# A change to a kernel

A Trainium2 kernel in raw Bass. Each change is traced through the code before it is run; then its result is given, and at the end why.

## The inputs

From the reference program:

~~~python
kernel_name = 'mk_perceiver_d1_seqx_r4_3e5853'
~~~

The reference program's inputs, by name, type and shape:

~~~text
x: float32 [16, 64, 256]
ctx_1024: float32 [16, 256, 256]
mask_BxS2_bk0: bool [16, 256]
L0_xattn_Wq: float32 [256, 256]
L0_xattn_Wkv: float32 [256, 512]
L0_xattn_Wproj: float32 [256, 256]
L0_xattn_bproj: float32 [256]
L0_attn_norm_w: float32 [256]
L0_attn_norm_b: float32 [256]
L0_attn_in_proj_w: float32 [1024, 256]
L0_attn_conv_w: float32 [512, 1, 4]
L0_attn_conv_b: float32 [512]
L0_attn_x_proj_w: float32 [33, 512]
L0_attn_dt_w: float32 [512, 1]
L0_attn_dt_b: float32 [512]
L0_attn_A_log: float32 [512, 16]
L0_attn_D_skip: float32 [512]
L0_attn_out_proj_w: float32 [256, 512]
L0_ffn_w_gate: float32 [1024, 256]
L0_ffn_w_up: float32 [1024, 256]
L0_ffn_w_down: float32 [256, 1024]
~~~

## The kernel

This version passes the check below. Parts that the changes do not touch are left out, as marked.

~~~python
from contextlib import ExitStack
import concourse.bass as bass
from concourse import mybir
ALU = mybir.AluOpType
ACT = mybir.ActivationFunctionType
AX = mybir.AxisListType.X
F32 = mybir.dt.float32
BF16 = mybir.dt.bfloat16
U8 = mybir.dt.uint8
P = 128
B, L, D = 16, 64, 256
LK = 256
H, HD = 16, 16
KD = D // P
NT = B * L // P
TK = 2 * LK
UNITS = 8
DI, DS, DC = 512, 16, 4
NC = DI // P
TG = 512
NG = B * L // TG
SG = TG // L
FI = 1024
NFI = FI // P
# ... lines 25 to 28 left out
VEC_CONVW, VEC_CONVB, VEC_DTW, VEC_DTB, VEC_D, VEC_ALOG, VEC_NW, VEC_NB = 0, 16, 20, 24, 28, 32, 96, 98
NVEC = 100
CON_ID, CON_PAR, CON_M64 = 0, 128, 130
NROWS = DS + 1
NCON = CON_M64 + L
B_ROW = 96
NH, GT = 2, TG // P
HN = DS // NH
# ... lines 37 to 43 stand in the diff
LAG_INVERT, LAG_COPY_ODD, LAG_COPY_EVEN = 1, 3, 3
PE_KEYS0, PE_KEYS1, PE_QUERIES_IN, PE_QUERIES, PE_VALS0 = 0, 2, 2, 3, 4
PE_VALS1, PE_PROJECT, PE_SCAN_IN = 5, 3, 6
# ... lines 47 to 51 left out
class Tile:
    def __init__(self, i, c):
        self.i, self.c, self.par = i, c, c % 2
        self.t = i * 2 + c
        self.half = i + c // 2
    def step(self, n):
        return Tile(self.i, self.c + n)
def build(nc, x, ctx_t, mask, wq, wkv, wproj, bproj, vecs, cons, win, wall, wout, wg, wu, wd, out):
    with ExitStack() as ctx:
        def sb(name, shape, dt=F32):
            return ctx.enter_context(nc.sbuf_tensor(name, shape, dt))
        from_one = {e: [] for e in (PE, ACTE, DVE, POOL, SP)}
        def sem(name, by=None):
            s = ctx.enter_context(nc.semaphore(name))
            if by is not None:
                from_one[by].append(s)
            return s
        con = sb("con", [P, NCON])
        vec = sb("vec", [P, NVEC])
        ident = con[:, CON_ID:CON_ID + P]
# ... lines 72 to 75 left out
        xnt = sb("xnt", [P, KD, NT * P])
# ... lines 77 to 90 left out
        a_neg = sb("a_neg", [P, NC, DS])
        zst = sb("zst", [P, NG, GT, DI])
        xc = sb("xc", [P, RING_X, TG])
        delta = sb("delta", [P, RING_X, TG])
        u_sb = sb("u_sb", [P, 2, TG])
        ones = u_sb[:, 0, 0:P]
        yz = sb("yz", [P, 2, TG])
        bsb = yz[:, 1]
        o_even = yz[:, 0, 0:D].rearrange("p (g q) -> p g q", g=4)
        att = yz[:, 0, D:2 * D].rearrange("p (g q) -> p g q", g=4)
        dtb = sb("dtb", [P, TG])
        bounce = nc.dram_tensor("bounce", (NG, NROWS, TG), F32).ap()
        bt = sb("bt", [P, GT, NH, HN])
        wgq = sb("wgq", [P, KD, FI], BF16)
        wuq = sb("wuq", [P, KD, FI], BF16)
        wdq = sb("wdq", [P, NFI, D], BF16)
# ... lines 107 to 113 stand in the diff
        sm = first_use(3072, 4096).rearrange("p (a n) -> p a n", a=UNITS)
        kt_sb = first_use(7168, 2048).rearrange("p (a k n) -> p a k n", a=2, k=KD)
        v_sb = first_use(9216, 2048).rearrange("p (a b k d) -> p a b k d", a=2, b=2, k=2)
# ... lines 117 to 124 left out
        xn1t = first_use(25344, 256).rearrange("p (k t) -> p k t", k=KD)
        wproj_sb = first_use(25600, 512).rearrange("p (k n) -> p k n", k=KD)
        bproj_sb = first_use(26112, 256)
# ... lines 128 to 137 stand in the diff
        f_s = [sb(f"f_s{t}", [P, 16]) for t in range(NT)]
        f_sg = [xc[:, 2 * k:2 * k + 2].rearrange("p a t -> p (a t)") for k in range(2)]
        f_gu = [zst[:, 0, 2 * k:2 * k + 2].rearrange("p a t -> p (a t)") for k in range(2)]
        f_gi = [delta[:, 2 * k:2 * k + 2].rearrange("p a t -> p (a t)") for k in range(2)]
        f_gqb = [bd[:, 0, k].bitcast(BF16) for k in range(2)]
        f_gqtb = [bd[:, 1, k].bitcast(BF16).rearrange("p (k t) -> p k t", k=NFI) for k in range(2)]
# ... lines 144 to 149 left out
        ps = ctx.enter_context(nc.psum_tensor("ps", [P, 8 * 512], F32))
        def bank(k, n=1):
            return ps[:, 512 * k:512 * (k + n)]
# ... lines 153 to 162 left out
        ln_stats = [sem(f"ln_stats{n}", DVE) for n in range(3)]
        ln_mv = [sem(f"ln_mv{n}", DVE) for n in range(3)]
        ln_ve = [sem(f"ln_ve{n}", POOL) for n in range(3)]
        ln_rstd = [sem(f"ln_rstd{n}", POOL) for n in range(3)]
        ln_out = [sem(f"ln_out{n}", DVE) for n in range(3)]
        xb_ready = sem("xb_ready", POOL)
        x1t_ready, x1t_sb = sem("x1t_ready", PE), sem("x1t_sb", ACTE)
        q_ready, q2_ready = sem("q_ready", PE), sem("q2_ready", DVE)
        k_ready = [sem("k_ready0", PE), sem("k_ready1", PE)]
        k_sb = [sem("k_sb0", ACTE), sem("k_sb1", DVE)]
        v_ready = [sem("v_ready0", PE), sem("v_ready1", PE)]
        v_in_sb = [sem("v_in_sb0", ACTE), sem("v_in_sb1", DVE)]
        maskf_ready = sem("maskf_ready", DVE)
        s_ready = sem("s_ready", PE)
        masked = sem("masked", DVE)
        expd = sem("expd", ACTE)
        rden_ready = sem("rden_ready", DVE)
        normed = sem("normed", POOL)
        pt_ready = sem("pt_ready", PE)
        pt_in_sb = [sem("pt_in_sb0", ACTE), sem("pt_in_sb1", DVE)]
        pv_done = sem("pv_done", PE)
        o_even_ready, att_ready = sem("o_even_ready", DVE), sem("att_ready", DVE)
        proj_ready, y1_ready = sem("proj_ready", PE), sem("y1_ready", DVE)
        resid_ready = sem("resid_ready", POOL)
        x3t_ready, xnt_ready = sem("x3t_ready", PE), sem("xnt_ready", ACTE)
        w_abs, w_sum, w_mean = sem("w_abs", ACTE), sem("w_sum"), sem("w_mean")
        w_inv, w_step = sem("w_inv"), sem("w_step")
        a_exp, a_ready = sem("a_exp"), sem("a_ready")
        inproj_ready, z_sb = sem("inproj_ready", PE), sem("z_sb", ACTE)
        conv_step, xc_ready = sem("conv_step", DVE), sem("xc_ready", ACTE)
        z_silu = sem("z_silu", ACTE)
# ... lines 194 to 203 stand in the diff
        outproj_ready, x2_ready = sem("outproj_ready", PE), sem("x2_ready", DVE)
        f_st, f_ve, f_rs = sem("f_st", DVE), sem("f_ve", POOL), sem("f_rs", POOL)
        f_xn, f_max, f_cl = sem("f_xn", POOL), sem("f_max", DVE), sem("f_cl", DVE)
        f_inv, f_sgs = sem("f_inv", DVE), sem("f_sgs", DVE)
        f_hi_ready, f_hq = sem("f_hi_ready", POOL), sem("f_hq", POOL)
        f_hqt, f_hqt_sb = sem("f_hqt", PE), sem("f_hqt_sb", ACTE)
        f_gate, f_up, f_silu = sem("f_gate", PE), sem("f_up", PE), sem("f_silu", ACTE)
        f_min2, f_max2 = sem("f_min2", DVE), sem("f_max2", DVE)
        f_gu_ready, f_cl2, f_inv2 = sem("f_gu_ready", DVE), sem("f_cl2", DVE), sem("f_inv2", DVE)
        f_a, f_os, f_gi_ready = sem("f_a", DVE), sem("f_os", DVE), sem("f_gi_ready", ACTE)
        f_gq, f_gqt, f_gqt_sb = sem("f_gq", DVE), sem("f_gqt", PE), sem("f_gqt_sb", ACTE)
        f_down, f_out = sem("f_down", PE), sem("f_out", DVE)
# ... lines 216 to 218 left out
        def count(n):
            return (max(n, 0) if isinstance(n, int) else n) + 1
# ... lines 221 to 223 left out
        def lagged(tile, u, lag, first, fn, only=None):
# ... lines 225 to 250 left out
        def _(sp):
# ... lines 252 to 274 left out
            for g in range(NG):
# ... lines 276 to 285 left out
                for nh in range(NH):
                    for tt in range(GT):
# ... lines 288 to 290 left out
                        rows = bounce[g, nh * HN:(nh + 1) * HN, tt * P:(tt + 1) * P]
# ... lines 292 to 302 left out
        def _(pe):
            start(pe, PE)
            def scores(tile, u):
# ... lines 306 to 311 left out
                for bb in range(2):
                    for v in (u, u + 1):
                        rows = slice(32 * (v % 4), 32 * (v % 4) + 32)
                        mm = pe.matmul(bank(v % 2)[:, bb * LK:(bb + 1) * LK],
# ... lines 316 to 327 left out
            def values(tile, u):
# ... lines 329 to 335 left out
                for bb in range(2):
                    for kt in range(2):
                        for j in range(4):
                            mm = pe.matmul(o_ps[32 * j:32 * j + 32, (hf * 2 + bb) * P:(hf * 2 + bb + 1) * P],
# ... lines 340 to 342 left out
            def keys(tile, hf):
# ... lines 344 to 348 left out
                for k in range(KD):
                    mm = pe.matmul(bank(6 - hf), wkv_sb[:, k, hf * P:(hf + 1) * P], ctx_sb[:, tile.par, k],
# ... lines 351 to 358 left out
            def queries(tile):
                pe.wait_ge(x1t_sb, count(tile.t + 1))
                pe.wait_ge(k_sb[0], count(tile.t + 1))
                for hf in range(KD):
                    for k in range(KD):
                        mm = pe.matmul(bank(6)[:, hf * P:(hf + 1) * P], wq_sb[:, k, hf * P:(hf + 1) * P],
                                       xn1t[:, k], start=k == 0, stop=k == KD - 1)
                mm.then_inc(q_ready, 1)
            def vals(tile, bb):
# ... lines 368 to 371 left out
                for kt in range(2):
                    for k in range(KD):
                        mm = pe.matmul(bank(5 + bb)[:, kt * D:(kt + 1) * D],
# ... lines 375 to 377 left out
            def project(tile, more):
# ... lines 379 to 381 left out
                for hf in range(KD):
                    mm = pe.matmul(bank(7)[:, 0:D], att[:, 2 * hf:2 * hf + 2].rearrange("p b q -> p (b q)"),
                                   wproj_sb[:, hf], start=hf == 0, stop=hf == KD - 1)
                mm.then_inc(proj_ready, 1)
            def scan_in(tile, b=7):
                pe.wait_ge(ln_out[2], count(tile.t + 1))
                for k in range(KD):
                    tr = pe.transpose(bank(b)[:, k * P:(k + 1) * P], xn3[:, k * P:(k + 1) * P], ident)
                tr.then_inc(x3t_ready, 1)
            def in_proj(g, m, k, free):
                if m == 0:
                    pe.wait_ge(loaded2, N_LOADED2)
                    pe.wait_ge(xnt_ready, count((g + 1) * GT * 2))
                pe.wait_ge(free[0], count(free[1]))
                for j in range(KD):
                    if m < NC:
                        mm = pe.matmul(bank(k), win_sb[:, j, m * P:(m + 1) * P], xnt[:, j, g * TG:(g + 1) * TG],
                                       start=j == 0, stop=j == KD - 1)
                    else:
                        at = (g * GT + m - NC) * P
                        mm = pe.matmul(bank(k), xnt[:, j, at:at + P], win_sb[:, j, DI:2 * DI],
                                       start=j == 0, stop=j == KD - 1)
                mm.then_inc(inproj_ready, 1)
# ... lines 405 to 458 left out
            t7 = Tile(0, NT - 1)
            for u in range(UNITS, UNITS + LAG_TURN):
                lagged(t7, u, LAG_TURN, False, turn_probs)
            for u in range(UNITS, UNITS + LAG_VALUES):
                lagged(t7, u, LAG_VALUES, False, values, (3, 7))
            def x_proj(g, c, k, free):
                pe.wait_ge(free[0], count(free[1]))
                pe.wait_ge(xc_ready, count(g * NC + c + 1))
                mm = pe.matmul(bank(k), wall_sb[:, c], xc[:, ring_x(g, c)], start=c == 0, stop=c == NC - 1)
                if c == NC - 1:
                    mm.then_inc(pr_ready, 1)
# ... lines 470 to 490 stand in the diff
                    pe.wait_ge(att_ready, count(NT))
                elif i == 1:
                    pe.wait_ge(bsb_ready, count(1))
                else:
                    pe.wait_ge(yz_ready, count(i - 1))
                pe.wait_ge(consts, N_LATE_CONSTS)
                pe.wait_ge(xc_ready, count(i + 1))
                for tt in range(GT):
                    mm = pe.matmul(bank(4 + i % 2)[:, tt * P:(tt + 1) * P],
                                   xc[:, i % RING_X, tt * P:(tt + 1) * P], diagd[:, i % NC],
                                   start=tt == 0, stop=False, skip_group_check=True)
                mm.then_inc(y_seed, 1)
            def inflow(hu):
                e = Half(hu)
                if hu < 2:
                    pe.wait_ge(masked, count(NT * 16))
                    pe.wait_ge(pt_in_sb[0], count(NT * 4))
# ... lines 508 to 529 stand in the diff
                pe.wait_ge(free[0], count(free[1]))
                pe.wait_ge(yz_ready, count(g * NC + NC))
                for c in range(NC):
                    tr = pe.transpose(bank(k)[:, c * P:(c + 1) * P], zst[:, g, tt, c * P:(c + 1) * P], ident)
                tr.then_inc(yzt_ready, 1)
            def out_proj(g, half, k, free):
                pe.wait_ge(free[0], count(free[1]))
                for tt in (2 * half, 2 * half + 1):
                    pe.wait_ge(yz_sb, count(g * GT + tt + 1))
                    for c in range(NC):
                        mm = pe.matmul(bank(k)[:, tt % 2 * D:(tt % 2 + 1) * D], yz[:, tt % 2, c * P:(c + 1) * P],
                                       wout_sb[:, c], start=c == 0, stop=c == NC - 1)
                    mm.then_inc(outproj_ready, 1)
            def out_proj_of(g, tt, k):
                pe.wait_ge(x2_ready, count(g * GT + tt // 2 * 2))
                pe.wait_ge(yz_sb, count(g * GT + tt + 1))
                for c in range(NC):
                    mm = pe.matmul(bank(k)[:, tt % 2 * D:(tt % 2 + 1) * D], yz[:, tt % 2, c * P:(c + 1) * P],
                                   wout_sb[:, c], start=c == 0, stop=c == NC - 1)
                mm.then_inc(outproj_ready, 1)
# ... lines 550 to 556 stand in the diff
                    pe.wait_ge(yz_ready, count(NG * NC - 1))
                for j in range(KD):
                    tr = pe.transpose(f_turn(k)[:, j * P:(j + 1) * P], f_hqb[t % 2][:, j * P:(j + 1) * P], identb[:])
                tr.then_inc(f_hqt, 1)
            def gates(t):
                pe.wait_ge(f_hqt_sb, count(max(t + 1, 2)))
                pe.wait_ge(f_silu, count(t))
                for n in range(2):
                    for j in range(KD):
                        mm = pe.matmul(bank(6 + n), f_hqtb[t % 2][:, j], wgq[:, j, n * 512:(n + 1) * 512],
                                       start=j == 0, stop=j == KD - 1)
                mm.then_inc(f_gate, 1)
            def up(t):
# ... lines 570 to 572 left out
                for n in range(2):
                    for j in range(KD):
                        mm = pe.matmul(bank(n), f_hqtb[t % 2][:, j], wuq[:, j, n * 512:(n + 1) * 512],
                                       start=j == 0, stop=j == KD - 1)
                mm.then_inc(f_up, 1)
            def activations(t):
                if t == 0:
                    pe.wait_ge(yz_ready, count(NG * NC))
# ... lines 581 to 586 left out
            def down(t):
                pe.wait_ge(f_gqt_sb, count(t + 1))
                if t == 0:
                    pe.wait_ge(yz_sb, count(NG * GT))
                pe.wait_ge(f_out, count(t))
                for j in range(NFI):
                    mm = pe.matmul(f_down_ps, f_gqtb[t % 2][:, j], wdq[:, j], start=j == 0, stop=j == NFI - 1)
                mm.then_inc(f_down, 1)
            pe.wait_ge(w_step, 9)
            for c in range(NC):
                x_proj(0, c, 5, (z_sb, NC - 1))
# ... lines 598 to 637 stand in the diff
                    in_proj(1, 5, 6, (bt_sb, 2))
# ... lines 639 to 658 stand in the diff
                    turn_gated(0, 2, 6, (yz_sb, 2))
                if hu == 46:
                    turn_gated(0, 3, 7, (x2_ready, 2))
# ... lines 662 to 670 stand in the diff
                    turn_input(0, 6)
                    turn_input(1, 7)
# ... lines 673 to 723 left out
        def _(act):
# ... lines 725 to 753 left out
            def copy_xnt(tile, b=7):
                act.wait_ge(x3t_ready, count(tile.t + 1))
                for k in range(KD):
                    act.activation(xnt[:, k, bass.ds(tile.t * P, P)], bank(b)[:, k * P:(k + 1) * P], ACT.Identity,
                                   scale=vec[:, VEC_NW + k:VEC_NW + k + 1], bias=vec[:, VEC_NB + k:VEC_NB + k + 1]
                                   ).then_inc(xnt_ready, 1)
# ... lines 760 to 784 left out
            def copy_gates(g, tt, k):
                act.wait_ge(inproj_ready, count(g * 2 * NC + NC + tt + 1))
                act.activation(zst[:, g, tt], bank(k), ACT.Copy).then_inc(z_sb, 1)
            def make_a():
                act.wait_ge(loaded2, N_LOADED2)
                act.activation(a_neg[:], a_neg[:], ACT.Exp).then_inc(a_exp, 1)
                act.wait_ge(a_exp, 1)
                act.mul(a_neg[:], a_neg[:], -1.0).then_inc(a_ready, 1)
# ... lines 793 to 798 left out
            def silu_xc(g, c):
                act.wait_ge(conv_step, count((g * NC + c) * DC + DC))
                act.activation(xc[:, ring_x(g, c)], xc[:, ring_x(g, c)], ACT.Silu).then_inc(xc_ready, 1)
            def silu_gates(g):
                act.wait_ge(z_sb, count(g * NC + NC))
                gates = zst[:, g].rearrange("p t d -> p (t d)")
                act.activation(gates, gates, ACT.Silu).then_inc(z_silu, 1)
            def copy_pr(g, k):
                act.wait_ge(pr_ready, count(g + 1))
# ... lines 808 to 820 stand in the diff
                if n == 0:
                    if sl < 2:
                        act.wait_ge(da_zero, count(sl + 1))
# ... lines 824 to 839 stand in the diff
                if g == 0 and tt < 2:
                    act.wait_ge(bt_ready, count(NG))
                    act.wait_ge(bounced, 16 * NG)
# ... lines 843 to 845 left out
                act.activation(yz[:, tt % 2], bank(k), ACT.Copy).then_inc(yz_sb, 1)
# ... lines 847 to 853 left out
            for u in range(UNITS, UNITS + LAG_COPY_EVEN):
                lagged(Tile(0, NT - 1), u, LAG_COPY_EVEN, False, copy_pt, (0, 2, 4, 6))
            copy_gates(0, 2, 5)
            copy_gates(0, 3, 6)
            for c in range(2, NC):
# ... lines 859 to 890 stand in the diff
            copy_gates(1, 3, 6)
            slot(8)
            slot(9)
            silu_gates(1)
            slot(10)
            slot(11)
# ... lines 897 to 905 left out
            def silu_gate(t):
# ... lines 907 to 909 left out
                act.activation(f_sg[t % 2], bank(6, 2), ACT.Silu, scale=f_s[t][:, C_SG:C_SG + 1]).then_inc(f_silu, 1)
            def round_inner(t):
                act.wait_ge(f_a, count(t + 1))
                act.wait_ge(f_gq, count(t - 1))
                act.activation(f_gi[t % 2], f_gu[t % 2], ACT.Copy, scale=f_s2[t][:, C_A:C_A + 1], bias=MAGIC
                               ).then_inc(f_gi_ready, 1)
            def copy_inner(t):
                act.wait_ge(f_gqt, count(t + 1))
                act.wait_ge(f_down, count(t - 1))
                act.activation(f_gqtb[t % 2].rearrange("p k t -> p (k t)"), bank(5).bitcast(BF16)[:, 0:FI], ACT.Copy
# ... lines 920 to 926 stand in the diff
            round_inner(0)
            silu_gate(2)
# ... lines 929 to 958 left out
        def _(dve):
# ... lines 960 to 1102 left out
            def late_constants():
                dve.tensor_copy(identb[:], ident).then_inc(consts, 1)
                for c in range(NC):
                    dve.tensor_scalar(diagd[:, c], ident, vec[:, VEC_D + c:VEC_D + c + 1], None, ALU.mult
                                      ).then_inc(consts, 1)
            def convolve(g, c):
                acc = xc[:, ring_x(g, c)].rearrange("p (s t) -> p s t", s=SG)
                inner = bank(7 - c % 2 if g else 5 + c % 2).rearrange("p (s t) -> p s t", s=SG)
# ... lines 1111 to 1117 stand in the diff
                    w = vec[:, VEC_CONVW + c * DC + tap:VEC_CONVW + c * DC + tap + 1]
                    if back == 0:
                        dve.tensor_scalar(acc, inner, w, vec[:, VEC_CONVB + c:VEC_CONVB + c + 1], ALU.mult,
                                          ALU.add).then_inc(conv_step, 1)
                    else:
                        dve.wait_ge(conv_step, count((g * NC + c) * DC + back))
                        dve.scalar_tensor_tensor(acc[:, :, back:], inner[:, :, 0:L - back], w, acc[:, :, back:],
                                                 ALU.mult, ALU.add).then_inc(conv_step, 1)
# ... lines 1126 to 1136 left out
            t7 = Tile(0, NT - 1)
            for u in range(UNITS, UNITS + max(LAG_INVERT, LAG_COPY_ODD)):
                lagged(t7, u, LAG_INVERT, False, invert_sums)
                lagged(t7, u, LAG_COPY_ODD, False, copy_pt, (1, 3, 5, 7))
            def scan(hu):
                e = Half(hu)
                if hu == 0:
                    dve.wait_ge(v_ready[1], count(NT))
# ... lines 1145 to 1152 stand in the diff
                g, c = i // NC, i % NC
                dve.wait_ge(y_acc, count(NH * GT * (i + 1)))
                dve.wait_ge(z_silu, count(g + 1))
                gates = zst[:, g, :, c * P:(c + 1) * P]
                dve.tensor_tensor(gates, bank(4 + i % 2).rearrange("p (t d) -> p t d", t=GT), gates, ALU.mult
                                  ).then_inc(yz_ready, 1)
            def copy_b(g, k):
                dve.wait_ge(bt_ready, count(g + 1))
# ... lines 1161 to 1170 stand in the diff
                for tt in (2 * half, 2 * half + 1):
                    r = resid[:, g * GT + tt]
                    dve.wait_ge(outproj_ready, count(g * GT + 2 * half + 2))
                    dve.tensor_tensor(r, bank((6 if half else 7) if g == 0 else 3)
                                      [:, tt % 2 * D:(tt % 2 + 1) * D], r, ALU.add).then_inc(x2_ready, 1)
            def input_row(t):
                return resid[:, t]
            def ffn_statistics(t):
                s = f_s[t]
                dve.wait_ge(x2_ready, count(t + 1))
# ... lines 1181 to 1184 left out
            def input_scale(t):
# ... lines 1186 to 1189 left out
                dve.tensor_reduce(col(C_M), f_h[t % 2], AX, ALU.max, apply_absolute_value=True).then_inc(f_max, 1)
                dve.wait_ge(f_max, count(t + 1))
                dve.tensor_scalar(col(C_CL), col(C_M), EPS, 1.0 / 127.0, ALU.max, ALU.mult).then_inc(f_cl, 1)
                dve.wait_ge(f_cl, count(t + 1))
                dve.reciprocal(col(C_INV), col(C_CL)).then_inc(f_inv, 1)
                dve.tensor_scalar(col(C_SG, 2), wmean[:, 0:2], col(C_CL), None, ALU.mult).then_inc(f_sgs, 1)
# ... lines 1196 to 1201 left out
            def least(t):
# ... lines 1203 to 1207 left out
                dve.scalar_tensor_tensor(f_s2[t][:, C_M2:C_M2 + 1], f_s2[t][:, C_MIN:C_MIN + 1], -1.0,
                                         f_s2[t][:, C_MAX:C_MAX + 1], ALU.mult, ALU.max).then_inc(f_max2, 1)
            def inner_scale(t):
# ... lines 1211 to 1215 left out
                dve.tensor_scalar(col(C_CL2), col(C_M2), up_scale, EPS, ALU.mult, ALU.max).then_inc(f_cl2, 1)
# ... lines 1217 to 1219 left out
                dve.tensor_scalar(col(C_A), col(C_INV2), up_scale, 127.0, ALU.mult, ALU.mult).then_inc(f_a, 1)
# ... lines 1221 to 1226 left out
            def output(t):
# ... lines 1228 to 1230 left out
                dve.scalar_tensor_tensor(f_o[t % 2][:], f_down_ps, f_s2[t][:, C_OUT:C_OUT + 1], input_row(t),
                                         ALU.mult, ALU.add).then_inc(f_out, 1)
            pick_heads(t7)
            add_proj(t7)
            dve.wait_ge(pv_done, count(NT * 2))
            dve.wait_ge(v_ready[1], count(NT))
# ... lines 1237 to 1250 stand in the diff
                    c = (9, 10, 13, 14).index(hu)
                    convolve(1, c)
                if hu % (NH * GT) == 3 and hu > NH * GT:
# ... lines 1254 to 1276 stand in the diff
                    input_scale((48, 51).index(hu))
            dve.wait_ge(yzt_ready, count(GT))
# ... lines 1279 to 1333 left out
        def _(pool):
# ... lines 1335 to 1346 left out
            def normalise(tile, u):
                pool.wait_ge(rden_ready, count(tile.t * 8 + (u + 1)))
                pool.sem_inc(passed, 1)
                for q in range(2):
                    s = sm[:, u, q * LK:(q + 1) * LK]
                    pool.tensor_scalar(s, s, rden[:, u, q:q + 1], 1.0, ALU.mult, ALU.mult).then_inc(normed, 1)
# ... lines 1353 to 1375 left out
            t7 = Tile(0, NT - 1)
            def spread_b(g, nh, tt):
                pool.wait_ge(bt_sb, count(g + 1))
                if g:
                    pool.wait_ge(db_ready, count((NC - 1) * NH * GT + nh * GT + tt + 1))
                pool.tensor_tensor(
                    bd[:, nh, tt].rearrange("p (n t) -> p n t", n=HN),
                    con[:, CON_M64:CON_M64 + L].unsqueeze(1).broadcast_to([P, HN, L]),
                    bt[:, tt, nh].unsqueeze(2).broadcast_to([P, HN, L]),
                    ALU.mult).then_inc(bd_ready, 1)
            def weigh(hu):
# ... lines 1387 to 1398 stand in the diff
                s = f_s[t]
                pool.wait_ge(f_st, count(t * 2 + 2))
# ... lines 1401 to 1406 stand in the diff
                                   ALU.mult).then_inc(f_xn, 1)
            def round_input(t):
                pool.wait_ge(f_inv, count(t + 1))
                pool.wait_ge(f_hq, count(t - 1))
                pool.tensor_scalar(f_hi[t % 2], f_h[t % 2], f_s[t][:, C_INV:C_INV + 1], MAGIC, ALU.mult, ALU.add
                                   ).then_inc(f_hi_ready, 1)
                if t == 0:
                    pool.wait_ge(delta_ready, count(NG * NC))
                pool.wait_ge(f_hi_ready, count(t + 1))
                pool.wait_ge(f_hqt, count(t - 1))
                pool.tensor_scalar(f_hqb[t % 2], f_hi[t % 2], MAGIC, 127.0, ALU.subtract, ALU.min).then_inc(f_hq, 1)
            pool.wait_ge(s_ready, count(NT * 8))
            pool.wait_ge(pt_ready, count(NT * 8))
            pool.wait_ge(w_step, 9)
            for k in range(2):
# ... lines 1422 to 1433 stand in the diff
                if hu in (2, 5, 7):
                    u_of(0, (2, 5, 7).index(hu) + 1)
                if hu in (23, 24, 36, 39):
                    u_of(1, (23, 24, 36, 39).index(hu))
                if 27 <= hu < 27 + NH * GT:
                    spread_b(1, (hu - 27) // GT, (hu - 27) % GT)
# ... lines 1440 to 1455 left out
def kernel(**inputs):
# ... lines 1457 to 1463 left out
    def rows(v):
# ... lines 1465 to 1504 left out
~~~

## The check

Each version is built for the chip and then run in the instruction-level simulator with its race detector on. The run must end, and the outputs must be finite and agree with the reference within bounds. A version can fail by a data race, a semaphore race, a deadlock, NaN or inf, wrong values, a read of memory that it has not written, or a refusal by the build. The simulator fills memory that was never written with NaN and refuses most reads of bytes that still belong to an earlier tile. The race detector takes semaphore waits and drains, with what follows from them, as order. Queue order serves between TensorE's matmuls and transposes, except in the row-tile case below; on another engine it does not order a compute instruction's write after an earlier compute instruction's read, whatever the distance. It also counts as data races, when nothing orders them, two engines on one PSUM bank and 32-partition quadrant, reads included; two matmuls from different row tiles of one tiling mode into one bank and quadrant; and two Pool instructions in which different Q7 cores both read or both write the same 16 partitions, the cores being counted from each operand's start partition. A wait on an engine's compute instruction covers its earlier compute instructions. Most reads of SBUF or PSUM bytes last written under another tensor's name are refused, padding included.

## Change 1, to the kernel above

~~~diff
--- before.py
+++ after.py
@@ -37,7 +37,7 @@
 HU = 2 * HN * L
 NHU = NG * NC * NH * GT
 NSLOT = NG * NC * NH
-RING_H, RING_X = 4, 5
+RING_H, RING_G, RING_X = 3, 3, 5
 LAG_ACC = 3
 PE, ACTE, DVE, POOL, SP = "tensor", "scalar", "vector", "pool", "sync"
 LAG_TURN, LAG_VALUES = 1, 3
@@ -107,7 +107,7 @@
         wsum = sb("wsum", [P, 3])
         wmean = sb("wmean", [P, 3])
         winv = sb("winv", [P, 3])
-        both = sb("both", [P, 26624])
+        both = sb("both", [P, 27648])
         def first_use(at, n):
             return both[:, at:at + n]
         q2 = first_use(0, 1024).rearrange("p (a k b r q) -> p a k b r q", a=2, k=KD, b=2, r=2)
@@ -128,10 +128,11 @@
         da = [both[:, 4096 * k:4096 * (k + 1)] for k in range(2)]
         cb = both[:, 8192:16384].rearrange("p (h t n) -> p h t n", h=NH, t=GT)
         bd = both[:, 16384:20480].rearrange("p (h t n) -> p h t n", h=NH, t=GT)
-        h_sb = both[:, 20480:24576].rearrange("p (k n) -> p k n", k=RING_H)
-        ut = both[:, 24576:26624].rearrange("p (i s d) -> p i s d", i=2, s=SG)
-        f_h = [sb(f"f_h{k}", [P, D])[:] for k in range(2)]
-        f_hi = [sb(f"f_hi{k}", [P, D])[:] for k in range(2)]
+        h_sb = both[:, 20480:23552].rearrange("p (k n) -> p k n", k=RING_H)
+        g_sb = both[:, 23552:26624].rearrange("p (k n) -> p k n", k=RING_G)
+        ut = both[:, 26624:27648].rearrange("p (i t d) -> p i t d", i=2, t=GT)
+        f_h = [xnt[:, 0, D * k:D * (k + 1)] for k in range(2)]
+        f_hi = [xnt[:, 1, D * k:D * (k + 1)] for k in range(2)]
         f_hqb = [dtb[:, P * k:P * (k + 1)].bitcast(BF16) for k in range(2)]
         f_hqtb = [dtb[:, P * (2 + k):P * (3 + k)].bitcast(BF16).rearrange("p (k t) -> p k t", k=KD)
                   for k in range(2)]
@@ -194,10 +195,11 @@
         pr_ready, bsb_ready = sem("pr_ready", PE), sem("bsb_ready", ACTE)
         bounced, dt_loaded, delta_ready = sem("bounced"), sem("dt_loaded"), sem("delta_ready", ACTE)
         bt_ready, bt_sb, bd_ready = sem("bt_ready", PE), sem("bt_sb", DVE), sem("bd_ready", POOL)
+        u_first = sem("u_first", DVE)
         u_ready, ut_ready = sem("u_ready", POOL), sem("ut_ready", PE)
         ut_dve, ut_act = sem("ut_dve", DVE), sem("ut_act", ACTE)
         c_loaded = [sem(f"c_loaded{n}") for n in range(NH * GT)]
-        da_zero, da_ready = sem("da_zero", POOL), sem("da_ready", ACTE)
+        da_zero, da_ready, da_first = sem("da_zero", POOL), sem("da_ready", ACTE), sem("da_first", ACTE)
         db_ready, h_ready = sem("db_ready", PE), sem("h_ready", DVE)
         g_ready, y_seed, y_acc = sem("g_ready", POOL), sem("y_seed", PE), sem("y_acc", PE)
         yz_ready, yzt_ready, yz_sb = sem("yz_ready", DVE), sem("yzt_ready", PE), sem("yz_sb", ACTE)
@@ -470,21 +472,18 @@
             def turn_b(g, k, free):
                 pe.wait_ge(free[0], count(free[1]))
                 pe.wait_ge(bsb_ready, count(g + 1))
-                rows = ident[:, B_ROW:B_ROW + DS].rearrange("p (h r n) -> p h r n", h=NH, r=2)
-                for s in range(SG):
-                    for r in range(2):
-                        out_v = bank(k)[L * r:L * (r + 1), 0:GT * DS].rearrange("p (t h s n) -> p t h s n", t=GT, h=NH, s=2)
-                        mm = pe.matmul(out_v[:, s // 2, :, s % 2], bsb[:, s * L:(s + 1) * L], rows[:, :, r],
-                                       start=True, stop=True)
+                for tt in range(GT):
+                    mm = pe.matmul(bank(k)[:, tt * DS:(tt + 1) * DS], bsb[:, tt * P:(tt + 1) * P],
+                                   ident[:, B_ROW:B_ROW + DS], start=True, stop=True)
                 mm.then_inc(bt_ready, 1)
-            def turn_u(i, half, k, free):
+            def turn_u(i, k, free):
                 pe.wait_ge(free[0], count(free[1]))
-                pe.wait_ge(u_ready, count(i + 1))
-                for s in range(4):
-                    at = (half * 4 + s) * L
-                    for r in range(2):
-                        mm = pe.matmul(bank(k)[L * r:L * (r + 1), s * P:(s + 1) * P],
-                                       u_sb[:, i % 2, at:at + L], ident, start=True, stop=True)
+                if i == 0:
+                    pe.wait_ge(u_first, count(1))
+                else:
+                    pe.wait_ge(u_ready, count(i))
+                for tt in range(GT):
+                    mm = pe.transpose(bank(k)[:, tt * P:(tt + 1) * P], u_sb[:, i % 2, tt * P:(tt + 1) * P], ident)
                 mm.then_inc(ut_ready, 1)
             def seed(i):
                 if i == 0:
@@ -508,22 +507,19 @@
                     pe.wait_ge(pt_in_sb[1], count(NT * 4))
                 pe.wait_ge(h_ready, count(hu - 1))
                 if e.idx in (2, 3):
-                    pe.wait_ge(ut_act, count((e.idx - 2) * 2 + e.tt // 2 + 1))
+                    pe.wait_ge(ut_act, count(e.idx - 1))
                 else:
-                    pe.wait_ge(ut_dve, count((e.idx if e.idx < 2 else e.idx - 2) * 2 + e.tt // 2 + 1))
+                    pe.wait_ge(ut_dve, count(e.idx + 1 if e.idx < 2 else e.idx - 1))
                 pe.wait_ge(bd_ready, count(e.g * NH * GT + e.block + 1))
                 for s in range(2):
-                    for r in range(2):
-                        out_v = bank(2 * (hu % 2) + r).rearrange("p (n s t) -> p n s t", s=2, t=L)
-                        mm = pe.matmul(out_v[:, :, s], ut[L * r:L * (r + 1), e.idx % 2, 2 * e.tt + s],
-                                       bd[L * r:L * (r + 1), e.nh, e.tt, s * HN // 2 * L:(s + 1) * HN // 2 * L],
-                                       start=True, stop=True, skip_group_check=True)
+                    mm = pe.matmul(bank(2 * (hu % 2) + s), ut[L * s:L * (s + 1), e.idx % 2, e.tt],
+                                   bd[L * s:L * (s + 1), e.nh, e.tt], start=True, stop=True)
                 mm.then_inc(db_ready, 1)
             def accumulate(hu):
                 e = Half(hu)
                 pe.wait_ge(g_ready, count(hu + 1))
                 for n in range(HN):
-                    mm = pe.matmul(bank(4 + e.idx % 2)[:, e.tt * P:(e.tt + 1) * P], h_sb[:, hu % RING_H, n * P:(n + 1) * P], ident, start=False,
+                    mm = pe.matmul(bank(4 + e.idx % 2)[:, e.tt * P:(e.tt + 1) * P], g_sb[:, hu % RING_G, n * P:(n + 1) * P], ident, start=False,
                                    stop=e.nh == NH - 1 and n == HN - 1, is_transpose=True, skip_group_check=True)
                 mm.then_inc(y_acc, 1)
             def turn_gated(g, tt, k, free):
@@ -550,7 +546,8 @@
             def turn_input(t, k):
                 pe.wait_ge(f_hq, count(t + 1))
                 if t < 2:
-                    pe.wait_ge(ut_dve, count(2 * (NG * NC - 2)))
+                    pe.wait_ge(x2_ready, count(GT))
+                    pe.wait_ge(ut_dve, count(NG * NC - 2))
                 else:
                     pe.wait_ge(f_hqt_sb, count(t))
                 if t == 2:
@@ -598,40 +595,36 @@
             pe.wait_ge(xnt_ready, count(NT * 2 - 2))
             project(t7, False)
             turn_b(0, 3, (pt_in_sb[1], NT * 4))
-            turn_u(0, 0, 6, (z_sb, NC))
-            turn_u(0, 1, 7, (y1_ready, NT))
-            seed(0)
-            seed(1)
+            turn_u(0, 6, (z_sb, NC))
             for hu in range(NHU):
                 inflow(hu)
+                if hu == 1:
+                    seed(0)
+                if hu == 2:
+                    seed(1)
                 if hu >= LAG_ACC:
                     accumulate(hu - LAG_ACC)
                 if hu == 4:
-                    turn_u(1, 0, 6, (ut_dve, 1))
-                if hu == 5:
-                    turn_u(1, 1, 7, (ut_dve, 2))
-                if hu == 7:
-                    pe.wait_ge(ut_dve, count(3))
-                    scan_in(t7, 6)
+                    turn_u(1, 6, (ut_dve, 1))
+                if hu == 6:
+                    pe.wait_ge(y1_ready, count(NT))
+                    scan_in(t7, 7)
                 if hu == 8:
-                    turn_u(2, 0, 7, (ut_dve, 4))
+                    turn_u(2, 6, (ut_dve, 2))
                 if hu == 9:
-                    turn_u(2, 1, 6, (xnt_ready, NT * 2))
-                    in_proj(1, 0, 7, (ut_act, 1))
+                    in_proj(1, 0, 7, (xnt_ready, NT * 2))
                 if hu == 10:
-                    in_proj(1, 1, 6, (ut_act, 2))
+                    in_proj(1, 1, 6, (ut_act, 1))
                 if hu == 12:
                     in_proj(1, 2, 7, (conv_step, (NC + 1) * DC))
                 if hu == 13:
                     in_proj(1, 3, 6, (conv_step, (NC + 2) * DC))
                 if hu == 16:
-                    turn_u(3, 0, 6, (conv_step, (NC + 4) * DC))
+                    turn_u(3, 6, (conv_step, (NC + 4) * DC))
                 if hu in (16, 17, 18, 19):
                     x_proj(1, hu - 16, 7, (conv_step, (NC + 3) * DC))
-                if hu == 18:
-                    turn_u(3, 1, 6, (ut_act, 3))
                 if hu == 21:
-                    turn_b(1, 6, (ut_act, 4))
+                    turn_b(1, 6, (ut_act, 2))
                 if hu == 22:
                     in_proj(1, 4, 7, (bsb_ready, 2))
                 if hu == 23:
@@ -639,20 +632,16 @@
                 if hu == 24:
                     in_proj(1, 6, 7, (z_sb, NC + 1))
                 if hu == 26:
-                    turn_u(4, 0, 6, (z_sb, NC + 2))
+                    in_proj(1, 7, 6, (z_sb, NC + 2))
                 if hu == 27:
-                    turn_u(4, 1, 7, (z_sb, NC + 3))
-                if hu == 29:
-                    in_proj(1, 7, 6, (ut_dve, 5))
+                    turn_u(4, 7, (z_sb, NC + 3))
                 if hu == 34:
-                    turn_u(5, 0, 7, (ut_dve, 6))
-                    turn_u(5, 1, 6, (z_sb, 2 * NC))
+                    turn_u(5, 6, (z_sb, 2 * NC))
                 if hu == 40:
-                    turn_u(6, 0, 7, (ut_dve, 7))
-                    turn_u(6, 1, 6, (ut_dve, 8))
+                    turn_u(6, 7, (ut_dve, 3))
                 if hu == 43:
-                    turn_gated(0, 0, 7, (ut_dve, 9))
-                    turn_gated(0, 1, 6, (ut_dve, 10))
+                    turn_gated(0, 0, 7, (ut_dve, 5))
+                    turn_gated(0, 1, 6, (ut_dve, 4))
                 if hu == 44:
                     out_proj(0, 0, 7, (yz_sb, 1))
                 if hu == 45:
@@ -662,9 +651,7 @@
                 if hu == 47:
                     out_proj(0, 1, 6, (yz_sb, 3))
                 if hu == 49:
-                    turn_u(7, 0, 7, (yz_sb, 4))
-                if hu == 50:
-                    turn_u(7, 1, 6, (x2_ready, 4))
+                    turn_u(7, 7, (yz_sb, 4))
                 if hu % (NH * GT) == 5 and NH * GT <= hu < NHU - NH * GT:
                     seed(hu // (NH * GT) + 1)
                 if hu == 53:
@@ -808,13 +795,21 @@
                 act.wait_ge(bounced, 16 * g)
                 act.wait_ge(bt_ready, count(g))
                 act.activation(bsb, bank(k), ACT.Copy).then_inc(bsb_ready, 1)
-            def softplus(g):
+            def softplus(g, cs):
                 act.wait_ge(dt_loaded, 16 * (g + 1))
-                act.wait_ge(u_ready, count(g * NC))
-                for c in range(NC):
+                act.wait_ge(u_ready, count(g * NC - 1))
+                for c in cs:
                     act.activation(delta[:, ring_x(g, c)], dtb[:], ACT.Softplus,
                                    scale=vec[:, VEC_DTW + c:VEC_DTW + c + 1],
                                    bias=vec[:, VEC_DTB + c:VEC_DTB + c + 1]).then_inc(delta_ready, 1)
+            def decay_first(half):
+                act.wait_ge(da_zero, count(1))
+                act.wait_ge(delta_ready, count(1))
+                tts = slice(GT // 2 * half, GT // 2 * (half + 1))
+                for n in range(HN):
+                    act.activation(da[0].rearrange("p (a s n t) -> p a s n t", a=GT, n=HN, s=2)[:, tts, :, n, 1:L],
+                                   delta[:, 0].rearrange("p (a s t) -> p a s t", a=GT, s=2)[:, tts, :, 1:L],
+                                   ACT.Exp, scale=a_neg[:, 0, n:n + 1]).then_inc(da_ready if half else da_first, 1)
             def decay(sl, n):
                 idx, nh = sl // NH, sl % NH
                 g, c = idx // NC, idx % NC
@@ -824,16 +819,16 @@
                     else:
                         act.wait_ge(h_ready, count(GT * (sl - 1)))
                     act.wait_ge(delta_ready, count(idx + 1))
-                act.activation(da[sl % 2].rearrange("p (a n s t) -> p a n s t", a=GT, n=HN, s=2)[:, :, n, :, 1:L],
+                act.activation(da[sl % 2].rearrange("p (a s n t) -> p a s n t", a=GT, n=HN, s=2)[:, :, :, n, 1:L],
                                delta[:, idx % RING_X].rearrange("p (a s t) -> p a s t", a=GT, s=2)[:, :, :, 1:L],
                                ACT.Exp, scale=a_neg[:, c, nh * HN + n:nh * HN + n + 1]).then_inc(da_ready, 1)
             def slot(sl):
                 for n in range(HN):
                     decay(sl, n)
-            def copy_ut(i, half, k):
-                act.wait_ge(ut_ready, count(2 * i + half + 1))
+            def copy_ut(i, k):
+                act.wait_ge(ut_ready, count(i + 1))
                 act.wait_ge(db_ready, count(NH * GT * (i - 1)))
-                act.activation(ut[:, i % 2, half * 4:half * 4 + 4].rearrange("p s d -> p (s d)"), bank(k), ACT.Copy
+                act.activation(ut[:, i % 2].rearrange("p t d -> p (t d)"), bank(k), ACT.Copy
                                ).then_inc(ut_act, 1)
             def copy_yz(g, tt, k):
                 act.wait_ge(yzt_ready, count(g * GT + tt + 1))
@@ -859,32 +854,29 @@
                 silu_xc(0, c)
             copy_pr(0, 5)
             silu_gates(0)
-            softplus(0)
+            softplus(0, [0])
             act.wait_ge(a_ready, 1)
             act.wait_ge(pv_done, count(NT * 2))
             act.wait_ge(v_ready[1], count(NT))
             act.wait_ge(w_step, 9)
             act.wait_ge(proj_ready, count(NT))
-            slot(0)
+            decay_first(0)
+            decay_first(1)
             slot(1)
+            softplus(0, range(1, NC))
             slot(2)
-            copy_xnt(Tile(0, NT - 1), 6)
-            copy_ut(2, 0, 7)
-            copy_ut(2, 1, 6)
+            copy_xnt(Tile(0, NT - 1), 7)
+            copy_ut(2, 6)
             slot(3)
             slot(4)
             for c in range(NC):
                 silu_xc(1, c)
-            copy_ut(3, 0, 6)
-            for n in range(4):
-                decay(5, n)
-            copy_ut(3, 1, 6)
-            for n in range(4, HN):
-                decay(5, n)
+            copy_ut(3, 6)
+            slot(5)
             copy_pr(1, 7)
             slot(6)
             copy_gates(1, 0, 7)
-            softplus(1)
+            softplus(1, range(NC))
             copy_gates(1, 1, 6)
             copy_gates(1, 2, 7)
             slot(7)
@@ -920,7 +912,7 @@
                                ).then_inc(f_gqt_sb, 1)
             act.wait_ge(y_seed, count(NG * NC))
             silu_gate(0)
-            act.wait_ge(u_ready, count(NG * NC))
+            act.wait_ge(u_ready, count(NG * NC - 1))
             act.wait_ge(db_ready, count(NHU))
             silu_gate(1)
             copy_input(2, 4)
@@ -1111,7 +1103,7 @@
                 dve.wait_ge(inproj_ready, count(g * 2 * NC + c + 1))
                 if g and c:
                     dve.wait_ge(y_seed, count(c))
-                    dve.wait_ge(u_ready, count(c))
+                    dve.wait_ge(u_ready, count(c - 1))
                     dve.wait_ge(pr_ready, count(1))
                 for back in range(DC):
                     tap = DC - 1 - back
@@ -1145,8 +1137,11 @@
                     dve.wait_ge(q_ready, count(NT))
                     dve.wait_ge(w_step, 9)
                 dve.wait_ge(db_ready, count(hu + 1))
-                dve.wait_ge(da_ready, count(HN * (e.slot + 1)))
-                dve.wait_ge(y_acc, count(hu - RING_H + 1))
+                if hu < GT // 2:
+                    dve.wait_ge(da_first, count(HN))
+                else:
+                    dve.wait_ge(da_ready, count(HN * (e.slot + 1)))
+                dve.wait_ge(g_ready, count(hu - RING_H + 1))
                 dve.tensor_tensor_scan(h_sb[:, hu % RING_H], da[e.slot % 2][:, e.tt * HU:(e.tt + 1) * HU],
                                        bank(2 * (hu % 2), 2), 0.0, ALU.mult, ALU.add).then_inc(h_ready, 1)
             def gate(i):
@@ -1161,10 +1156,10 @@
                 if g:
                     dve.wait_ge(bd_ready, count(NH * GT))
                 dve.tensor_copy(bt[:].rearrange("p t h n -> p (t h n)"), bank(k)[:, 0:GT * DS]).then_inc(bt_sb, 1)
-            def copy_ut(i, half, k):
-                dve.wait_ge(ut_ready, count(2 * i + half + 1))
+            def copy_ut(i, k):
+                dve.wait_ge(ut_ready, count(i + 1))
                 dve.wait_ge(db_ready, count(NH * GT * (i - 1)))
-                dve.tensor_copy(ut[:, i % 2, half * 4:half * 4 + 4].rearrange("p s d -> p (s d)"), bank(k)
+                dve.tensor_copy(ut[:, i % 2].rearrange("p t d -> p (t d)"), bank(k)
                                 ).then_inc(ut_dve, 1)
             def add_scan(g, half):
                 dve.wait_ge(resid_ready, count(NT))
@@ -1237,14 +1232,16 @@
             dve.wait_ge(q_ready, count(NT))
             dve.wait_ge(proj_ready, count(NT))
             copy_b(0, 3)
-            copy_ut(0, 0, 6)
-            copy_ut(0, 1, 7)
+            dve.wait_ge(delta_ready, count(1))
+            dve.wait_ge(xc_ready, count(1))
+            dve.tensor_tensor(u_sb[:, 0], delta[:, 0], xc[:, 0], ALU.mult).then_inc(u_first, 1)
+            copy_ut(0, 6)
             for hu in range(NHU):
                 scan(hu)
                 if hu == 1:
                     norm_y1(t7)
-                if hu in (5, 6):
-                    copy_ut(1, hu - 5, 1 + hu)
+                if hu == 5:
+                    copy_ut(1, 6)
                 if hu == 4:
                     norm_z(t7)
                 if hu in (9, 10, 13, 14):
@@ -1254,23 +1251,18 @@
                     gate(hu // (NH * GT) - 1)
                 if hu == 21:
                     copy_b(1, 6)
-                if hu in (27, 28):
-                    copy_ut(4, hu - 27, 6 if hu == 27 else 7)
-                if hu == 34:
-                    copy_ut(5, 0, 7)
-                    copy_ut(5, 1, 6)
-                if hu == 40:
-                    copy_ut(6, 0, 7)
+                if hu == 28:
+                    copy_ut(4, 7)
+                if hu == 35:
+                    copy_ut(5, 6)
                 if hu == 41:
-                    copy_ut(6, 1, 6)
+                    copy_ut(6, 7)
                 if hu == 44:
                     add_scan(0, 0)
                 if hu == 47:
                     add_scan(0, 1)
-                if hu == 49:
-                    copy_ut(7, 0, 7)
                 if hu == 50:
-                    copy_ut(7, 1, 6)
+                    copy_ut(7, 7)
                 if hu in (45, 46, 49, 50):
                     ffn_statistics((45, 46, 49, 50).index(hu))
                 if hu in (48, 51):
@@ -1387,12 +1379,15 @@
                 e = Half(hu)
                 pool.wait_ge(h_ready, count(hu + 1))
                 pool.wait_ge(c_loaded[e.block], 16 * (e.g + 1))
-                h = h_sb[:, hu % RING_H]
-                pool.tensor_tensor(h, h, cb[:, e.nh, e.tt], ALU.mult).then_inc(g_ready, 1)
+                pool.wait_ge(y_acc, count(hu - RING_G + 1))
+                pool.tensor_tensor(g_sb[:, hu % RING_G].rearrange("p (n s t) -> p s n t", n=HN, s=2),
+                                   h_sb[:, hu % RING_H].rearrange("p (s n t) -> p s n t", n=HN, s=2),
+                                   cb[:, e.nh, e.tt].rearrange("p (n s t) -> p s n t", n=HN, s=2), ALU.mult
+                                   ).then_inc(g_ready, 1)
             def u_of(g, c):
                 pool.wait_ge(delta_ready, count(g * NC + c + 1))
                 pool.wait_ge(xc_ready, count(g * NC + c + 1))
-                pool.wait_ge(ut_ready, count(2 * (g * NC + c - 1)))
+                pool.wait_ge(ut_ready, count(g * NC + c - 1))
                 pool.tensor_tensor(u_sb[:, c % 2], delta[:, ring_x(g, c)], xc[:, ring_x(g, c)], ALU.mult
                                    ).then_inc(u_ready, 1)
             def normal_input(t):
@@ -1401,6 +1396,8 @@
                 pool.tensor_tensor(s[:, C_VE:C_VE + 1], s[:, C_MV + 1:C_MV + 2], eps[:], ALU.add).then_inc(f_ve, 1)
                 pool.wait_ge(f_ve, count(t + 1))
                 pool.tensor_tensor(s[:, C_RS:C_RS + 1], s[:, C_VE:C_VE + 1], neg_half[:], ALU.pow).then_inc(f_rs, 1)
+                if t == 0:
+                    pool.wait_ge(inproj_ready, count(NG * 2 * NC))
                 pool.wait_ge(f_rs, count(t + 1))
                 pool.wait_ge(f_hi_ready, count(t - 1))
                 pool.tensor_scalar(f_h[t % 2], resid[:, t], s[:, C_MV:C_MV + 1], s[:, C_RS:C_RS + 1], ALU.subtract,
@@ -1422,12 +1419,10 @@
                 pool.memset(da[k].rearrange("p (s t) -> p s t", t=L)[:, :, 0:1], 0.0).then_inc(da_zero, 1)
             spread_b(0, 0, 0)
             rstds(1, t7)
-            u_of(0, 0)
-            spread_b(0, 0, 1)
+            for b in range(1, NH * GT):
+                spread_b(0, b // GT, b % GT)
             for hu in range(NHU - 1):
                 weigh(hu)
-                if hu < NH * GT - 2:
-                    spread_b(0, (hu + 2) // GT, (hu + 2) % GT)
                 if hu == 2:
                     rstds(2, t7)
                     pool_resid(t7)
~~~

### Trace

1. Hunks in order.
- Rings: `RING_H` 4→3, new `RING_G` = 3.
- `both` grows by 1024 columns; `h_sb` 20480:23552, new `g_sb` 23552:26624, `ut` 26624:27648; `f_h`, `f_hi` move into `xnt`.
- New semaphores `u_first`, `da_first`.
- `turn_b`: 4 matmuls. `turn_u`: 4 transposes, one `ut_ready` per i.
- `inflow`: new counts, one matmul per s into `bank(2*(hu%2)+s)`. `accumulate` reads `g_sb`.
- `turn_input`: adds `x2_ready`, halves `ut_dve`.
- PE schedule: seeds move into the loop; banks 6, 7 reassigned.
- ACT: `softplus(g, cs)`, `decay_first`, `da` layout (a s n t), `copy_ut(i, k)`, new order.
- DVE: `convolve` count, `scan` waits, `copy_ut`, first `u_sb` product, schedule.
- Pool: `weigh` out of place, `u_of` count, `inproj_ready` wait, all `spread_b(0)` first.

2. Space. `both` adds 4096 bytes, four [P,256] fp32 tensors leave, 4096 bytes: net zero.

3. `count`. It reads as max(n,0)+1, yet passing code waits `ut_dve, count(12)` after 12 increments. Lines 216–218 and 221–223, the latter with `start`, are left out; the constants of the passing code fit count(n) as n events.

4. Shapes. HU = 1024. `turn_b`: lhsT [128,128], rhs [128,16], output 64 columns, nothing accumulates. `inflow`: lhsT [64,128], rhs `bd[rows, nh, tt]` [64,512], one bank each. `bd[p,n,t]` = M64[p,t]·B[token p, n], so bank s holds (n t) of sequence s; the pair is (s n t), matching `da` (a s n t) and `h_sb`. `weigh` writes `g_sb` as (n s t), so `n*P:(n+1)*P` is 128 tokens; `cb` keeps (n s t). Rows 0:64 always go to even banks, 64:128 to odd banks, so the two row tiles never share one. Layouts agree.

5. Event counts. `u_ready`: 7 increments (i = 1..7), so u_i gives count i. `turn_u(i)` waits count(i); the final wait is 7. `ut_dve` order: i = 0,1,4,5,6,7 gives 1..6; `ut_act`: i = 2,3 gives 1,2. `inflow` idx 0→1, 1→2, 2→`ut_act` 1, 4→3, 7→6. `u_of` for i waits `ut_ready` i−1, the turn of i−2, last reader of that slot. `scan`: `da_ready` reaches 8 after `decay_first(1)`, 16 after `slot(1)`; hu 0,1 need tts 0:2, `da_first` 8. All match.

6. Does `softplus(1)`, waiting `u_ready` count(3), overwrite live `delta`? With `ring_x` = idx % 5, idx 4..7 take slots 4,0,1,2. u1, u2 are covered by 3; u0 on DVE precedes u2 through `u_first` → `turn_u(0)` → `ut_ready` 1. Decay reads on ACT up to `slot(6)`: that slot waits `h_ready` 20, after scans that waited `da_ready` 40; `copy_pr(1, 7)` and `copy_gates(1, 0, 7)` wait on PE at hu 19 and 22, where `inflow(22)` waited `h_ready` 21, scan 20, `da_ready` 48, slot 5 (idx 2). `decay_first(0)` is covered by `da_ready` 8. Ordered. `convolve(1,1)` rewrites `xc` slot 0 after `inproj_ready` 10, past `turn_u(0)`.

7. Rings. `scan(hu)` waits `g_ready` hu−2, weigh(hu−3), sole reader of the slot. `weigh(hu)` waits `y_acc` hu−2, accumulate(hu−3), issued after `inflow(hu)`, which `scan(hu)` needs anyway. `accumulate(hu−3)` needs only weigh(hu−3): no cycle.

8. Banks 6 and 7, PE writer against previous reader.
- 6: `turn_u(0)` `z_sb` 4; `turn_u(1)` `ut_dve` 1; `turn_u(2)` `ut_dve` 2; `in_proj(1,1)` `ut_act` 1; hu 13, 16 unchanged `conv_step`; `turn_b(1)` `ut_act` 2; hu 23 `bt_sb` 2; hu 26 `z_sb` 6; `turn_u(5)` `z_sb` 8; `turn_gated(0,1)` `ut_dve` 4 (i = 5); `turn_input(0, 6)` `x2_ready` 4.
- 7: `scan_in` `y1_ready` 8; `in_proj(1,0)` `xnt_ready` 16; `turn_u(4)` `z_sb` 7; `turn_u(6)` `ut_dve` 3; `turn_gated(0,0)` `ut_dve` 5; `turn_u(7)` `yz_sb` 4; `turn_input(1, 7)` `ut_dve` 6.
Every wait names the last reader.

9. Deadlock at the start? ACT: `slot(1)` needs `da_zero` 2 and `delta_ready` 1, then `softplus(0, 1..3)`. Pool: `u_of(0,1)` at hu 2 needs `delta_ready` 2 and `ut_ready` 0. PE hu 4 `turn_u(1)` needs it and is served. `slot(2)` waits `h_ready` 4; scan 3 needs `da_ready` 8. `scan_in` at hu 6 needs `norm_z` after scan 4; `inflow(6)` waits `h_ready` 5 likewise. `inflow(8)` needs `copy_ut(1)` after scan 5. `turn_u(2)` needs `u_of(0,2)` after weigh 5. `slot(3)` waits `h_ready` 8 after `copy_xnt`, `copy_ut(2)`, both fed by PE hu ≤ 8. Scan 12 needs `slot(3)`: free. `rstds(1, t7)` on Pool precedes the spreads while `norm_y1` follows scan 1; their bodies are left out, order unchanged apart from spreads, which need only `bt_sb` 1.

10. Later cycles. PE hu 26 needs `copy_gates(1,1)`, after `softplus(1)`, needing u3 (weigh 7). `turn_u(4)` at 27 needs `u_of(1,0)` after weigh 23 and `copy_gates(1,2)`, fed at hu 24. `copy_gates(1,3)` is fed at hu 26; scan 28 needs `slot(7)`, which precedes it. DVE `copy_ut(4)` after scan 28 waits `db_ready` 24. `copy_ut(5)` after scan 35: PE hu 34. `copy_ut(6)` after scan 41 waits `db_ready` 40; PE 43 waits on it. `copy_ut(7)` after scan 50, needed at hu 53. None closes a loop.

11. Moved seeds. `seed(0)` precedes `accumulate(0)` at hu 3, `seed(1)` precedes `accumulate(8)`. Bank 5's earlier reader `copy_pr(0, 5)` is covered by `bsb_ready` 1.

12. Aliases in `both`. `g_sb` now covers `xn1t`, `wproj_sb`, `bproj_sb` (25344–26368), in slots 1 (24576:25600) and 2. `weigh(1)` follows scan 1; DVE waited `q_ready` 8 and `proj_ready` 8 before the loop, covering PE reads. `bproj_sb` is read in `add_bias` on Pool; `add_proj(t7)` on DVE waits `xb_ready` before the scans, and `h_ready` covers earlier DVE work; those bodies are left out. `ut` lies in new columns, written fully before `inflow` reads. `u_sb[:,0]` holds `ones`: the new DVE write follows `delta_ready` 1 and DVE's waits; the readers of `ones` are left out, and PE waited `w_step` 9 before `x_proj`, which leads to `dt_loaded`.

13. `f_h`, `f_hi` in `xnt`, same tensor name. Last PE reader is `in_proj(1,7)`, `inproj_ready` 16, waited at t == 0; ACT writes precede it through `xnt_ready`. `f_hi` writes follow on Pool through `f_inv`.

14. `spread_b(0, ·)` back to back on Pool: disjoint `bd` blocks, all operands from partition 0, so the same cores. Attention-phase users of those bytes are left out; blocks now come earlier, but after `bt_sb` 1, which follows DVE's waits on `pv_done`, `v_ready[1]`, `q_ready`, `proj_ready`, and Pool's `w_step` 9. `ln`-stage tensors for t7 (`norm_y1`, `norm_z`) cannot be placed; `att_ready`-side views are elsewhere.

15. Weighing. No fault appears in the printed lines. The riskiest new access is `weigh` writing `g_sb` over `wproj_sb` and `bproj_sb`, closed by `dve.wait_ge(proj_ready, count(NT))` and `pool.wait_ge(h_ready, count(hu + 1))`. Residual risk lies with hidden aliases under the earlier spreads. The version is expected to pass.

Verdict before the run: it passes the check (chance of passing: 77 in 100).

### Result

The version passed the check. It also gave the right result on a Trainium2 chip.

## Why change 1 passed

A near version failed with a data race:

~~~text
PsumBankConflict: PSUM bank conflict (core 0): PE WRITE(ps) and the earlier PE WRITE(ps) both use PSUM bank 1, partitions 0-31, and nothing orders them: the earlier instruction is PE instruction #845 and engine PE is only synchronized with PE instructions through #843. PSUM collision: two Tensor Engine matmuls from different row tiles (stationary operands at SBUF partitions 64 and 0, tiling mode 64x128) write the same PSUM bank quadrant (partitions 0-127 and 0-127) without ordering. The PE array runs different row tiles of one tiling mode concurrently; on trn2 this is NRT error 1004 (PSUM_COLLISION) at 4 or more fp32 columns per matmul and silently wrong sums at 1-2 columns.
[cut]
~~~

From that version to this one (the hunks that bear on the fault; 6 others are left out):

~~~diff
--- before.py
+++ after.py
@@ -511,11 +512,7 @@
                     pe.wait_ge(ut_dve, count(e.idx + 1 if e.idx < 2 else e.idx - 1))
                 pe.wait_ge(bd_ready, count(e.g * NH * GT + e.block + 1))
-                for r in range(2):
-                    for s in range(2):
-                        half = s ^ r
-                        out_v = bank(2 * (hu % 2) + half).rearrange("p (n s t) -> p n s t", s=2, t=L)
-                        mm = pe.matmul(out_v[:, :, s], ut[L * s:L * (s + 1), e.idx % 2, e.tt],
-                                       bd[L * s:L * (s + 1), e.nh, e.tt, half * HN // 2 * L:(half + 1) * HN // 2 * L],
-                                       start=True, stop=True, skip_group_check=True)
+                for s in range(2):
+                    mm = pe.matmul(bank(2 * (hu % 2) + s), ut[L * s:L * (s + 1), e.idx % 2, e.tt],
+                                   bd[L * s:L * (s + 1), e.nh, e.tt], start=True, stop=True)
                 mm.then_inc(db_ready, 1)
             def accumulate(hu):
@@ -811,5 +808,5 @@
                 tts = slice(GT // 2 * half, GT // 2 * (half + 1))
                 for n in range(HN):
-                    act.activation(da[0].rearrange("p (a n s t) -> p a n s t", a=GT, n=HN, s=2)[:, tts, n, :, 1:L],
+                    act.activation(da[0].rearrange("p (a s n t) -> p a s n t", a=GT, n=HN, s=2)[:, tts, :, n, 1:L],
                                    delta[:, 0].rearrange("p (a s t) -> p a s t", a=GT, s=2)[:, tts, :, 1:L],
                                    ACT.Exp, scale=a_neg[:, 0, n:n + 1]).then_inc(da_ready if half else da_first, 1)
@@ -823,5 +820,5 @@
                         act.wait_ge(h_ready, count(GT * (sl - 1)))
                     act.wait_ge(delta_ready, count(idx + 1))
-                act.activation(da[sl % 2].rearrange("p (a n s t) -> p a n s t", a=GT, n=HN, s=2)[:, :, n, :, 1:L],
+                act.activation(da[sl % 2].rearrange("p (a s n t) -> p a s n t", a=GT, n=HN, s=2)[:, :, :, n, 1:L],
                                delta[:, idx % RING_X].rearrange("p (a s t) -> p a s t", a=GT, s=2)[:, :, :, 1:L],
                                ACT.Exp, scale=a_neg[:, c, nh * HN + n:nh * HN + n + 1]).then_inc(da_ready, 1)
@@ -1383,6 +1380,9 @@
                 pool.wait_ge(h_ready, count(hu + 1))
                 pool.wait_ge(c_loaded[e.block], 16 * (e.g + 1))
-                h = h_sb[:, hu % RING_H]
-                pool.tensor_tensor(h, h, cb[:, e.nh, e.tt], ALU.mult).then_inc(g_ready, 1)
+                pool.wait_ge(y_acc, count(hu - RING_G + 1))
+                pool.tensor_tensor(g_sb[:, hu % RING_G].rearrange("p (n s t) -> p s n t", n=HN, s=2),
+                                   h_sb[:, hu % RING_H].rearrange("p (s n t) -> p s n t", n=HN, s=2),
+                                   cb[:, e.nh, e.tt].rearrange("p (n s t) -> p s n t", n=HN, s=2), ALU.mult
+                                   ).then_inc(g_ready, 1)
             def u_of(g, c):
                 pool.wait_ge(delta_ready, count(g * NC + c + 1))
~~~

The tightest place is `inflow`. Its matmuls take the stationary operand from `ut[L * s:L * (s + 1), ...]`, partitions 0 to 63 or 64 to 127. These are two row tiles, and each writes all 128 output partitions. The message and the Trainium skill page "PSUM — Partial Sum Buffer" give the same rule: different row tiles of one tiling mode may not write one bank and quadrant without synchronization, and queue order does not supply it.

`bank(2 * (hu % 2) + s)` keeps the rule. One index picks both rows and bank, so rows from 0 reach banks 0 and 2, and rows from 64 reach banks 1 and 3. The starting kernel had the same tie through `r`.

The near version chose the bank by `half = s ^ r`. For even `hu`, its four matmuls go to bank 0 (rows from 0), bank 1 (64), bank 1 (0) and bank 0 (64), with no wait between them. The second and third are the only two of these that write bank 1, and they match the report: bank 1, partitions 64 and 0, tiling mode 64x128.

One sequence per bank makes the scan input (s n t). So `da` becomes `(a s n t)`, and `weigh` writes `g_sb` back in (n s t) order.

The trace in hindsight. Step 4 decided it: "Rows 0:64 always go to even banks, 64:128 to odd banks". Step 15 ranked `weigh` over `wproj_sb` as riskiest, while the near version failed in `inflow`.

Step 9 holds two false statements. It says that `rstds(1, t7)` precedes the spreads, but `spread_b(0, 0, 0)` comes before it; only the other seven follow. It also says "order unchanged apart from spreads", but the change also removes `u_of(0, 0)` from Pool.

Several steps rested on left-out lines: 3 (`start`, on which the reading of `count` depends), 6 (`ring_x`), 8 (`add_proj`, `f_turn`), 12 (readers of `ones`, the route to `dt_loaded`) and 14 (aliases under `bd`). The pass settles those doubts for the check, the earlier spreads included.

To carry over. When a change reshuffles matmuls whose stationary operands start at different partitions (0 and 64 here), list the row tile and PSUM bank of each in issue order. Confirm that no bank and quadrant is written by two row tiles of one tiling mode without a wait or an explicit drain between them.
